# A change to a kernel

A Trainium2 kernel in raw Bass. Each change is traced through the code before it is run; then its result is given, and at the end why.

## The inputs

From the reference program:

~~~python
kernel_name = 'mk_decoder_postln_d1_seqx_r4_a7d312'
~~~

The reference program's inputs, by name, type and shape:

~~~text
x: float32 [16, 128, 256]
ctx_1024: float32 [16, 128, 256]
L0_attn_A: float32 [64, 64]
L0_attn_Bw: float32 [64, 256]
L0_attn_Bb: float32 [64]
L0_attn_Cw: float32 [256, 64]
L0_attn_Cb: float32 [256]
L0_attn_Dw: float32 [256, 256]
L0_attn_Db: float32 [256]
L0_attn_W_ih: float32 [384, 256]
L0_attn_b_ih: float32 [384]
L0_attn_W_hh: float32 [384, 128]
L0_attn_b_hh: float32 [384]
L0_attn_proj_w: float32 [256, 128]
L0_attn_proj_b: float32 [256]
L0_attn_gate_w: float32 [2, 256]
L0_attn_gate_b: float32 [2]
L0_xattn_Wq: float32 [256, 256]
L0_xattn_Wk: float32 [256, 256]
L0_xattn_Wv: float32 [256, 256]
L0_ffn_gate_w: float32 [256, 8]
L0_ffn_gate_b: float32 [8]
L0_ffn_w1: float32 [8, 256, 1024]
L0_ffn_b1: float32 [8, 1024]
L0_ffn_w2: float32 [8, 1024, 256]
L0_ffn_b2: float32 [8, 256]
~~~

## The kernel

This version passes the check below. Parts that the changes do not touch are left out, as marked.

~~~python
from contextlib import ExitStack
import concourse.bass as bass
from concourse import mybir
F32 = mybir.dt.float32
U32 = mybir.dt.uint32
F16 = mybir.dt.float16
BF16 = mybir.dt.bfloat16
ALU = mybir.AluOpType
ACT = mybir.ActivationFunctionType
AX = mybir.AxisListType
B, N, D = 16, 128, 256
SSM, RNN = 64, 128
FF, E = 1024, 8
S = B * N
CAP = int(1.25 * S / E)
CT = -(-CAP // 128)
P = 128
ST = P // B
TILES = S // P
CH = 2 * ST
CHUNKS = N // CH
HD = D // P
FK = FF // P
EPS = 1e-5
Q_UP, K_UP, V_UP = 2.0 ** 7, 2.0 ** 12, 2.0 ** 12
TINY = 1e-24
PAIRS = ((0, 0), (1, 0), (0, 1))
W_UP = 2.0 ** 11
V_STEP = 12
RET_DOWN = 2.0 ** -8
CC = {}
# ... lines 32 to 37 left out
CW = _at
def mk_decoder_kernel(nc, xtok, xT, ctxT, consts, AbE, BwT, CwE, DwT, W_ihT, b_rows, bsel, iota, W_hhT, projT,
                      gateT, gate_b, WqT, WkT, WvT, rgwT, rgb, w1, b1, w2, b2, out):
    x2_d = nc.dram_tensor("x2_d", (S, D), F32, kind="Internal").ap()
    ybuf = nc.dram_tensor("ybuf", (2 * S, D), F32, kind="Internal").ap()
    with ExitStack() as ctx:
        def sb(name, shape, dt=F32):
            return ctx.enter_context(nc.sbuf_tensor(name, shape, dt))
        def sem(name):
            return ctx.enter_context(nc.semaphore(name))
        cst = sb("cst", [P, CW])
        def con(name):
            return cst[:, CC[name][0]:CC[name][1]]
# ... lines 51 to 92 left out
        def view(a, at, *dims):
            w = 1
            for d_ in dims:
                w *= d_
            ap = a[:, at:at + w]
            return ap if len(dims) == 1 else ap.rearrange("p (a b) -> p a b", a=dims[0])
# ... lines 99 to 102 left out
        kp = [sb(f"kp{i}", [P, HD, S], F16) for i in range(2)]
# ... lines 104 to 110 left out
        und = sb("und", [P, 3])
# ... lines 112 to 121 left out
        x1R = sb("x1R", [P, HD, 2 * P])
        tm = sb("tm", [P, 4, 2 * P])
        wsq = tm[:, 0:HD, :]
        qr = sb("qr", [P, HD, 2 * P])
        qp = [sb(f"qp{i}", [P, HD, B, CH], F16) for i in range(2)]
        ret = sb("ret", [P, B, CH])
        rp = [sb(f"rp{i}", [P, B, CH], F16) for i in range(2)]
        sT = sb("sT", [P, HD, 2 * P])
# ... lines 130 to 181 left out
        def quarter(a1, a2, p):
            return a1[:, :, p * FF // 2:(p + 1) * FF // 2] if p < 2 else a2[:, (p - 2) * FK // 2:(p - 1) * FK // 2, :]
# ... lines 184 to 198 left out
        bank = [ctx.enter_context(nc.psum_tensor(f"bank{i}", [P, 512], F32)) for i in range(8)]
        RZ = bank[0:2]
        NS = bank[2:4]
        FB = bank[4]
        QB = bank[5]
        TB = bank[6]
        SC = bank[7]
        NW = 2 * ST * B
# ... lines 207 to 216 left out
        def ev(ap):
            return ap.rearrange("p (c two) -> p c two", two=2)[:, :, 0]
        def od(ap):
            return ap.rearrange("p (c two) -> p c two", two=2)[:, :, 1]
        def h_of(j, s):
            return od(hist[j][:, s * 2 * B:(s + 1) * 2 * B])
        def prev(j, s):
            return (j, s - 1) if s else (1 - j, ST - 1)
        def halves(bk):
            return bk[:, 0:2 * (P + E)].rearrange("p (h c) -> p h c", h=2)[:, :, 0:P]
        xT_d = xT.rearrange("(h p) c -> p h c", p=P)
# ... lines 228 to 232 left out
        def _(sp):
            def load_in(k, j, first=False):
                if not first:
                    sp.wait_ge(q["in_done"], k - 1)
                sp.dma_start(xin_t[j][:], xT_d[:, :, bass.ts(k, P)]).then_inc(q[f"xin{j}"], 16)
            def load_fin(k, j, first=False):
                if not first:
                    sp.wait_ge(q["fuse_b"], k - 1)
                sp.dma_start(xfin_t[j][:], xT_d[:, :, bass.ts(k, P)]).then_inc(q[f"xfin{j}"], 16)
                sp.dma_start(xres[j][:], xtok[bass.ts(k, P), :]).then_inc(q[f"xres{j}"], 16)
# ... lines 243 to 273 left out
            def store_x2(c):
                sp.wait_ge(q["x2_ready"], 2 * c + 3)
                sp.dma_start(x2_d[bass.ds(2 * c * P, 2 * P), :].rearrange("(k p) d -> p k d", p=P), x2[:, bass.ds(2 * c, 2), :]).then_inc(q["x2_st"], 16)
            def inputs(g):
                load_in(2 * g + 2, 0)
                load_fin(2 * g + 2, 0)
                load_in(2 * g + 3, 1)
                load_fin(2 * g + 3, 1)
# ... lines 282 to 307 left out
        def _(pool):
            def rot_k(i):
                pool.wait_ge(q["k_mul"], 4 * (i + 1))
                pool.tensor_tensor(kT[:, 0, bass.ts(i, 512)], ktm[:, 0, :], ktm[:, 1, :], ALU.subtract).then_inc(q["k_rot"], 1)
                pool.tensor_tensor(kT[:, 1, bass.ts(i, 512)], ktm[:, 2, :], ktm[:, 3, :], ALU.add).then_inc(q["k_rot"], 1)
            def rstd(var, eps, out_, ready, done, scratch, n):
                pool.wait_ge(var, n)
                pool.tensor_tensor(scratch[0], scratch[1], epst[:, 0:scratch[0].shape[-1]], ALU.add).then_inc(eps, 1)
                pool.wait_ge(eps, n)
                pool.tensor_tensor(out_, scratch[0], mhalf[:, 0:scratch[0].shape[-1]], ALU.pow).then_inc(done, 1)
            def rstd_1(n):
                rstd(q["var1"], q["eps1"], rs1[:], None, q["rstd1"], (ve1[:], mv1[:, 1:2]), n + 1)
            def rot_q(c):
                for h, op in enumerate((ALU.subtract, ALU.add)):
                    pool.wait_ge(q["qmul_ready"], 2 * c + h + 1)
                    pool.tensor_tensor(qr[:, h, :], tm[:, 2 * h, :], tm[:, 2 * h + 1, :], op).then_inc(q["qr_ready"], 1)
            def q_low(c):
                for h in range(HD):
                    pool.wait_ge(q["qh_ready"], 2 * c + h + 1)
                    pool.tensor_tensor(qp[1][:, h].rearrange("p b t -> p t b"), qr[:, h, :].rearrange("p (t b) -> p t b", b=B),
                                       qp[0][:, h].rearrange("p b t -> p t b"), ALU.subtract).then_inc(q["ql_ready"], 1)
            def ret_low(c):
                pool.wait_ge(q["rh_ready"], c + 1)
                pool.tensor_tensor(rp[1][:], ret[:], rp[0][:], ALU.subtract).then_inc(q["rl_ready"], 1)
            def rstd_2(c):
                rstd(q["var2"], q["eps2"], rs2[:], None, q["rstd2"], (ve2[:], mv2[:, :, 1]), c + 1)
            def iteration(g, A, M):
                if A:
                    rstd_1(2 * g - 2)
                    rstd_1(2 * g - 1)
                if M:
                    ret_low(g - 2)
                if A:
                    rot_q(g - 1)
                if M:
                    rstd_2(g - 2)
                if A:
                    q_low(g - 1)
            pool.memset(ones[:], 1.0).then_inc(q["init_p"], 1)
            pool.memset(mhalf[:], -0.5).then_inc(q["init_p"], 1)
            pool.memset(epst[:], EPS).then_inc(q["init_p"], 1)
            pool.wait_ge(q["init_v"], INIT_V)
            pool.wait_ge(q["init_p"], INIT_P)
            for i in range(8):
                pool.dma_start(ybuf[i * 4 * P:(i + 1) * 4 * P, :].rearrange("(k p) d -> p k d", p=P),
                               zero[:].unsqueeze(1).to_broadcast([P, 4, D])).then_inc(q["zrow"], 16)
            for i in range(4):
                rot_k(i)
            pool.wait_ge(q["nrm_done"], 1)
            pool.tensor_tensor(inv[:], nrm[:], mhalf[:], ALU.pow).then_inc(q["inv_done"], 1)
            iteration(0, False, False)
            iteration(1, True, False)
            with pool.Fori(2, CHUNKS) as g:
                iteration(g, True, True)
            rstd_1(TILES - 2)
            rstd_1(TILES - 1)
            ret_low(CHUNKS - 2)
            rot_q(CHUNKS - 1)
            rstd_2(CHUNKS - 2)
            q_low(CHUNKS - 1)
            ret_low(CHUNKS - 1)
            rstd_2(CHUNKS - 1)
            for j in range(2):
                w = slice(j * TILES, (j + 1) * TILES)
                pool.wait_ge(q["hi1_ready"], j + 1)
                pool.tensor_tensor(hit[:, w, :], hi1[:, w, :], con("tok").unsqueeze(2).to_broadcast([P, TILES, E * CT]),
                                   ALU.mult).then_inc(q["hit_ready"], 1)
            def norms(e):
                pool.wait_ge(q["wnrm_ready"], 2 * e + 2)
                pool.tensor_tensor(winv[e % 2][:], wnrm[e % 2][:], mhalf[:, 0:2], ALU.pow).then_inc(q["winv_ready"], 1)
            norms(0)
            pool.wait_ge(q["x2_st"], 16 * CHUNKS)
            pool.wait_ge(q["gix_ready"], 1)
            def slots(e):
                for c in range(CT):
                    yield c, min(P, CAP - c * P), slice(e * CT + c, e * CT + c + 1)
            def gather(e):
                if e >= 2:
                    pool.wait_ge(q["xtr_ready"], e - 1)
                for c, m, col in slots(e):
                    pool.indirect_dma_start(
                        xe[e % 2][0:m, c, :], None, x2_d[:, :], bass.IndirectOffsetOnAxis(ap=gix[0:m, col], axis=0),
                        bounds_check=S - 1, oob_is_err=False).then_inc(q[f"xe{e % 2}"], 16)
            def scatter(e):
                pool.wait_ge(q["yt_ready"], 2 * e + 2)
                for c, m, col in slots(e):
                    pool.indirect_dma_start(
                        ybuf[:, :], bass.IndirectOffsetOnAxis(ap=six[0:m, col], axis=0), yt[e % 2][0:m, c, :], None,
                        bounds_check=2 * S - 1, oob_is_err=False).then_inc(q[f"yst{e % 2}"], 16)
# ... lines 397 to 408 left out
            def first_choice(c):
                pool.wait_ge(q["c_w"], c + 1)
                if c >= 2:
                    pool.wait_ge(q["c_b"], 2 * c - 3)
                pool.tensor_tensor(ca[2 * c % 4], yg[c][:, 0, :], x2[:, 2 * c, :], ALU.add).then_inc(q["c_even"], 1)
            def rstd_3(c):
                pool.wait_ge(q["var3"], c + 1)
                pool.tensor_tensor(ng3[:, c, :], zero[:, 0:2], mv3[:, c, :, 0], ALU.subtract).then_inc(q["neg3"], 1)
                pool.tensor_tensor(ve3[:], mv3[:, c, :, 1], epst[:, 0:2], ALU.add).then_inc(q["eps3"], 1)
                pool.wait_ge(q["eps3"], c + 1)
                pool.tensor_tensor(rs3[:, c, :], ve3[:], mhalf[:, 0:2], ALU.pow).then_inc(q["pow3"], 1)
                pool.wait_ge(q["neg3"], c + 1)
                pool.wait_ge(q["pow3"], c + 1)
                pool.tensor_tensor(nm3[:, c, :], ng3[:, c, :], rs3[:, c, :], ALU.mult).then_inc(q["rstd3"], 1)
# ... lines 423 to 428 left out
        def _(act):
            def rec(g, j, s):
                t = CH * g + ST * j + s
                act.wait_ge(q["rz_ready"], t + 1)
                nc.scalar.activation(od(rzb[:]), RZ[j][:, s * 2 * B:(s + 1) * 2 * B], ACT.Sigmoid).then_inc(q["r_ready"], 1)
                nc.scalar.activation(sgb[:], RZ[j][0:SSM, NW + s * B:NW + (s + 1) * B], ACT.Sigmoid).then_inc(q["sg_ready"], 1)
                act.wait_ge(q["npre_ready"], t + 1)
                nc.scalar.activation(od(nb[:]), od(ub[:]), ACT.Tanh).then_inc(q["n_ready"], 1)
            def gates(n):
                act.wait_ge(q["fin_ready"], n + 1)
                for i in range(2):
                    nc.scalar.activation(gxs[:, i:i + 1], TB[:, i:i + 1], ACT.Sigmoid, bias=gb[:, i:i + 1]).then_inc(q["gx_ready"], 1)
            def x1T_copy(c):
                act.wait_ge(q["x1tr_ready"], c + 1)
                for h in range(HD):
                    nc.scalar.copy(x1T[:, h, :], TB[:, h * 256:(h + 1) * 256]).then_inc(q["x1T_ready"], 1)
            def x1R_copy(c, first=False):
                act.wait_ge(q["x1T_ready"], 2 * c + 2)
                if not first:
                    act.wait_ge(q["res_ready"], 2 * c)
                nc.scalar.copy(x1R[:], x1T[:]).then_inc(q["x1R_ready"], 1)
            def q_high(c):
                for h in range(HD):
                    act.wait_ge(q["qr_ready"], 2 * c + h + 1)
                    nc.scalar.copy(qp[0][:, h].rearrange("p b t -> p t b"),
                                   qr[:, h, :].rearrange("p (t b) -> p t b", b=B)).then_inc(q["qh_ready"], 1)
            def ret_high(c):
                act.wait_ge(q["ret_ready"], c + 1)
                nc.scalar.copy(rp[0][:], ret[:]).then_inc(q["rh_ready"], 1)
            def w_square(i):
                if i == 0:
                    act.wait_ge(q["w_k"], 16)
                    act.wait_ge(q["w_att"], 32)
                else:
                    act.wait_ge(q["wsqs"], i)
                nc.scalar.activation(wsq, (wq, wk, wv)[i][:], ACT.Square, accum_out=sq[:, i:i + 1]).then_inc(q["wsqs"], 1)
            def v_out(b):
                act.wait_ge(q["v_mm"], b + 1)
                nc.scalar.copy(vt[:, b, :], QB[:, 0:D]).then_inc(q["v_copy"], 1)
            def k_high(i):
                act.wait_ge(q["k_rot"], 8)
                nc.scalar.activation(kp[0][:, i // 4, bass.ts(i % 4, 512)], kT[:, i // 4, bass.ts(i % 4, 512)], ACT.Copy,
                                     scale=scl[:, 1:2]).then_inc(q["kv_hi"], 1)
            def v_high(i):
                act.wait_ge(q["v_copy"], 2 * i + 2)
                nc.scalar.activation(vp[0][:, 2 * i:2 * i + 2, :], vt[:, 2 * i:2 * i + 2, :], ACT.Copy,
                                     scale=scl[:, 2:3]).then_inc(q["kv_hi"], 1)
            def iteration(g, A, M):
                for s in range(CH):
                    rec(g, s // ST, s % ST)
                    if A and s == 1:
# ... lines 480 to 488 left out
                    if A and s == 14:
                        q_high(g - 1)
                    if not A and 8 <= s < 11:
                        w_square(s - 8)
                    if not A and s >= V_STEP:
                        v_out(s - V_STEP)
                    if A and not M:
                        if s + CH - V_STEP < B:
                            v_out(s + CH - V_STEP)
                        if s == 0:
                            act.wait_ge(q["scl_done"], 1)
                        if s < 8:
                            k_high(s)
                        elif s < 12:
                            v_high(2 * s - 16)
                            v_high(2 * s - 15)
            act.wait_ge(q["init_v"], INIT_V)
            act.wait_ge(q["init_p"], INIT_P)
            act.wait_ge(q["w_rec"], 16 * 4)
            iteration(0, False, False)
            iteration(1, True, False)
            with act.Fori(2, CHUNKS) as g:
                iteration(g, True, True)
            gates(TILES - 1)
            ret_high(CHUNKS - 2)
            x1T_copy(CHUNKS - 1)
            x1R_copy(CHUNKS - 1)
            q_high(CHUNKS - 1)
            def squares(e, j, i):
                for p in range(4):
                    if p % 2 == 0:
                        act.wait_ge(q[f"w{p // 2 + 1}l{j}"], 16 * i + 16)
                    src = quarter(w1t[j], w2t[j], p)
                    if p > 1 or not (isinstance(e, int) and e == 0):
                        act.wait_ge(q["wsq_ready"], 5 * e + max(p - 1, 0))
                    nc.scalar.activation(wjunk[p % 2].rearrange("p (a b) -> p a b", a=src.shape[1]), src, ACT.Square,
                                         accum_out=wsum2[j][:, p // 2, p % 2:p % 2 + 1]).then_inc(q["wsq_ready"], 1)
                act.wait_ge(q["wsq_ready"], 5 * e + 3)
                nc.scalar.activation(wjunk[0][:, 0:FK], b1t[:, bass.ds(e * FK, FK)], ACT.Square,
                                     accum_out=wsum2[j][:, 0, 2:3]).then_inc(q["wsq_ready"], 1)
            def w_high(e, j, p):
                if p == 0:
                    act.wait_ge(q["wscl_ready"], 4 * e + 1)
                nc.scalar.activation(quarter(w1p[j][0], w2p[j][0], p), quarter(w1t[j], w2t[j], p), ACT.Copy,
                                     scale=wscl[j][:, p // 2:p // 2 + 1]).then_inc(q["w_hi"], 1)
            def exponentials(part, a, b):
                act.wait_ge(q["rt"], RT_EXP[part])
                nc.scalar.activation(pe_[:, a:b, :], pe_[:, a:b, :], ACT.Exp).then_inc(q["ract"], 1)
            exponentials(0, 0, TILES - 2)
            ret_high(CHUNKS - 1)
            act.wait_ge(q["w_late"], 80)
            squares(0, 0, 0)
            squares(1, 1, 0)
            exponentials(1, TILES - 2, TILES)
            def rows_high(e, j):
                act.wait_ge(q["xtr_ready"], e + 1)
                for h in range(HD):
                    nc.scalar.copy(xp[j][0][:, h, :], bank[h][:, 0:CAP]).then_inc(q["xhi_ready"], 1)
            def hidden(e, j, f):
                act.wait_ge(q["h_mm"], FK * e + f + 1)
                if f == 0:
                    act.wait_ge(q["wscl_ready"], 4 * e + 4)
                if f >= 4:
                    act.wait_ge(q["h_lo"], FK * e + f - 3)
                nc.scalar.activation(h32[:, f % 4, :], bank[2 + f % 4][:, 0:CAP], ACT.Relu,
                                     bias=b1s[j][:, f:f + 1]).then_inc(q["h32_ready"], 1)
            def expert(i, j):
                e = 2 * i + j
                last = isinstance(e, int) and e == E - 1
                for f in range(FK):
# ... lines 559 to 580 left out
            def weighted(c):
                act.wait_ge(q[f"yl{c}"], 32)
                nc.scalar.activation(yg[c][:, 0, :], yg[c][:, 0, :], ACT.Copy, scale=wt[:, 0, 2 * c:2 * c + 1]).then_inc(q["c_w"], 1)
# ... lines 584 to 596 left out
        def _(pe):
            def mm(out_, lhsT, rhs, start=True, stop=True):
                return nc.tensor.matmul(out_, lhsT, rhs, start=start, stop=stop, skip_group_check=True)
            def in_a(n, j):
                pe.wait_ge(q[f"xin{j}"], 16 * ((n - j) // 2 + 1) if isinstance(n, int) else 8 * n + (16 - 8 * j))
                mm(RZ[j][:, 0:NW], bzq[:, 0:RNN], bst[:, 0:NW], True, False)
                mm(NS[j][:, 0:NW], bzq[:, 0:RNN], bst[:, NW:2 * NW], True, False)
                in_half(j, 0)
            def in_half(j, h):
                for i in range(3):
                    if i < 2:
                        o = RZ[j][:, 0:NW].rearrange("p (s i b) -> p i s b", i=2, b=B)[:, i]
                    else:
                        o = NS[j][:, 0:NW].rearrange("p (s b two) -> p two s b", two=2, b=B)[:, 1]
                    mm(o, wih[:, h, i * RNN:(i + 1) * RNN], xin_t[j][:, h, :].rearrange("p (s b) -> p s b", b=B), False, False)
                return mm(RZ[j][0:SSM, NW:NW + P], bw[:, h, :], xin_t[j][:, h, :], False, False)
            def in_b(j):
                in_half(j, 1).then_inc(q["in_done"], 1)
            def rec(g, j, s):
                t = CH * g + ST * j + s
                pj, ps = prev(j, s)
                rz = [RZ[j][:, s * 32 + i * 16:s * 32 + (i + 1) * 16] for i in range(2)]
                hn = ev(NS[j][:, s * 32:s * 32 + 32])
                def parts(i, h, n):
                    for k in range(n):
                        last = mm((rz + [hn])[i], whp[k][:, i * RNN:(i + 1) * RNN], h, False, False)
                    return last
                pe.wait_ge(q["hs_done"], t + 1)
                mm(RZ[j][0:SSM, NW + s * B:NW + (s + 1) * B], at_w[:], hsb[pj][:, ps * B:(ps + 1) * B], False, False)
                pe.wait_ge(q["h1_done"], t + 1)
                parts(0, od(h1[:]), 3)
# ... lines 628 to 633 left out
            def fin_a(n, j):
                pe.wait_ge(q[f"xfin{j}"], 16 * ((n - j) // 2 + 1) if isinstance(n, int) else 8 * n + (16 - 8 * j))
                if not isinstance(n, int) or n >= 1:
                    pe.wait_ge(q["fuse_b"], n)
                mm(FB[:, 0:D], hsb[j][:], cwe[:], True, False)
                mm(FB[:, 0:D], xfin_t[j][:, 0, :], dw[:, 0, :], False, False)
                mm(FB[:, D:2 * D], ones16[:], bzq[:, RNN:RNN + D], False, False)
            def fin_b(n, j):
                mm(FB[:, 0:D], xfin_t[j][:, 1, :], dw[:, 1, :], False, True)
                mm(FB[:, D:2 * D], od(hist[j][:]), pw[:], False, True)
                for h in range(HD):
                    last = mm(TB[:, 0:2], xfin_t[j][:, h, :], gw[:, h, :], h == 0, h == 1)
                last.then_inc(q["fin_ready"], 1)
            def x1_tr(c):
                pe.wait_ge(q["x1_ready"], 2 * c + 2)
                for j in range(2):
                    for h in range(HD):
                        last = nc.tensor.transpose(TB[:, h * 256 + j * P:h * 256 + (j + 1) * P], x1[j][:, h * P:(h + 1) * P], ident)
                last.then_inc(q["x1tr_ready"], 1)
            def q_proj(c, o):
                if o == 0:
                    pe.wait_ge(q["x1T_ready"], 2 * c + 2)
                for h in range(HD):
                    last = mm(TB[:, o * 256:(o + 1) * 256], wq[:, h, o * P:(o + 1) * P], x1T[:, h, :], h == 0, h == 1)
                if o == 1:
                    last.then_inc(q["q_ready"], 1)
            def scores(c, part):
                if part == 0:
                    pe.wait_ge(q["x2_ready"], 2 * c + 1)
                    pe.wait_ge(q["ql_ready"], 2 * c + 2)
                for b in range(part * B // 2, (part + 1) * B // 2):
                    for i, (x, y, h) in enumerate((x, y, h) for x, y in PAIRS for h in range(HD)):
                        last = mm(SC[:, b * CH:(b + 1) * CH], kp[x][:, h, b * N:(b + 1) * N], qp[y][:, h, b, :], i == 0, i == 5)
                if part == 1:
                    last.then_inc(q["sc_ready"], 1)
            def mix(c, part):
                if part == 0:
                    pe.wait_ge(q["rl_ready"], c + 1)
                for b in range(part * B // 2, (part + 1) * B // 2):
                    for h in range(HD):
                        for i, (x, y) in enumerate(PAIRS):
                            last = mm(QB[:, h * 256:(h + 1) * 256].rearrange("p (t b) -> p t b", b=B)[:, :, b],
                                      vp[x][:, b, h * P:(h + 1) * P], rp[y][:, b, :], i == 0, i == 2)
                if part == 1:
                    last.then_inc(q["pv_ready"], 1)
            def back(c):
                pe.wait_ge(q["res_ready"], 2 * c + 2)
                for j, bk in enumerate((QB, SC)):
                    for h in range(HD):
                        last = mm(bk[:, h * P:h * P + P + E], sT[:, h, j * P:(j + 1) * P], rgi[:, h, :], h == 0, h == 1)
                last.then_inc(q["back_ready"], 1)
            def k_mm(u):
                i, o = u // 2, u % 2
                pe.wait_ge(q[f"ctx_load{i}"], 16)
                if i >= 1:
                    pe.wait_ge(q["k_mul"], 4 * i - 2 + 2 * o)
                for h in range(HD):
                    last = mm((QB, SC)[o][:], wk[:, h, o * P:(o + 1) * P], ctxb[:, h, bass.ts(i, 512)], h == 0, h == 1)
                last.then_inc(q["k_mm"], 1)
            def v_mm(b):
                if b == 0:
                    pe.wait_ge(q["k_mul"], 16)
                else:
                    pe.wait_ge(q["v_copy"], b)
                for h in range(HD):
                    last = mm(QB[:, 0:D], ctxb[:, h, b * N:(b + 1) * N], wv[:, h, :], h == 0, h == 1)
                last.then_inc(q["v_mm"], 1)
            def sums():
                pe.wait_ge(q["wsqs"], 3)
                pe.wait_ge(q["cstat"], 2)
                pe.wait_ge(q["w_late"], 80)
                mm(SC[:, 0:4], ones[:], sq[:, 0:4], True, False)
                mm(SC[:, 3:4], ones[:], sq[:, 4:5], False, True)
                for h in range(HD):
                    last = mm(SC[:, 8:8 + E], ones[:], rgw[:, h, :], h == 0, h == 1)
                last.then_inc(q["nsum"], 1)
            def iteration(g, A, M, has_next):
                for s in range(CH):
                    rec(g, s // ST, s % ST)
                    if A and s == 0:
# ... lines 714 to 755 left out
                    elif not M:
                        if s + CH - V_STEP < B:
                            v_mm(s + CH - V_STEP)
                        if s == 15:
                            pe.wait_ge(q["kv_lo"], 16)
# ... lines 761 to 766 left out
            in_b(0)
            pe.wait_ge(q["wsplit"], 4)
            iteration(0, False, False, True)
            iteration(1, True, False, True)
            with pe.Fori(2, CHUNKS - 1) as g:
                iteration(g, True, True, True)
            iteration(CHUNKS - 1, True, True, False)
            c = CHUNKS - 1
            pe.wait_ge(q["hs_done"], N + 1)
            pe.wait_ge(q["h2_done"], N + 1)
            fin_a(TILES - 1, 1)
            pe.wait_ge(q["gx_ready"], 2 * TILES - 2)
            fin_b(TILES - 1, 1)
            scores(c - 1, 0)
            scores(c - 1, 1)
            pe.wait_ge(q["gx_ready"], 2 * TILES)
            x1_tr(c)
            mix(c - 1, 0)
            mix(c - 1, 1)
            q_proj(c, 0)
            q_proj(c, 1)
            back(c - 1)
            scores(c, 0)
            scores(c, 1)
            mix(c, 0)
            mix(c, 1)
            back(c)
            pe.wait_ge(q["rt"], RT_CUM)
            flat = [x[:].rearrange("p e k -> p (e k)") for x in (pre, msk, suf)]
            for i, name in enumerate(("le", "diag", "lt")):
                last = mm(bank[0][:, 0:E * TILES], con(name), flat[i], i == 0, i == 2)
            last.then_inc(q["rmm"], 1)
            def norms(e, j, bk=1):
                pe.wait_ge(q["wsq_ready"], 5 * e + 5)
                mm(bank[bk][:, 384:390], ones[:], wsum2[j][:].rearrange("p w k -> p (w k)")).then_inc(q["wnsum"], 1)
            norms(0, 0, 6)
            ps = bank[1]
            for n in range(2 * TILES):
                if n % TILES == 0:
                    pe.wait_ge(q["hit_ready"], n // TILES + 1)
                if n % 8 == 0:
                    pe.wait_ge(q["ix_ready"], n // 8 + 1)
                mm(ps[:, 0:E * CT], lo1[:, n, :], hit[:, n, :], n == 0, False)
                if n >= TILES:
                    last = mm(ps[:, 64:64 + E * CT], lo1[:, n, :], hi1[:, n, :], False, n == 2 * TILES - 1)
            last.then_inc(q["imm"], 1)
            def rows_T(e, j, i, free=True):
                pe.wait_ge(q[f"xe{j}"], 16 * CT * (i + 1))
                if free:
                    pe.wait_ge(q["yt_ready"], 2 * e - 4)
                if not (isinstance(e, int) and e == 0):
                    pe.wait_ge(q["wnrm_ready"], 2 * e + 1)
                for c in range(CT):
                    m = min(P, CAP - c * P)
                    for h in range(HD):
                        last = nc.tensor.transpose(bank[h][:, c * P:c * P + m], xe[j][0:m, c, h * P:(h + 1) * P], ident[0:m, 0:m])
                last.then_inc(q["xtr_ready"], 1)
            def hidden(e, j, f):
                if f >= 4:
                    pe.wait_ge(q["h32_ready"], FK * e + f - 3)
                if f % 4 == 0:
                    pe.wait_ge(q["w_lo"], 4 * e + f // 4 + 1)
                for h in range(HD):
                    for n, (a, b) in enumerate(PAIRS):
                        last = mm(bank[2 + f % 4][:, 0:CAP], w1p[j][a][:, h, f * P:(f + 1) * P], xp[j][b][:, h, :],
                                  h == n == 0, h == 1 and n == 2)
                last.then_inc(q["h_mm"], 1)
            def results_T(e):
                pe.wait_ge(q["yT_ready"], 2 * e + 2)
                for c in range(CT):
                    m = min(P, CAP - c * P)
                    for h in range(HD):
                        w = c * D + h * P
                        last = nc.tensor.transpose(bank[w // 512][0:m, w % 512:w % 512 + P], yT[:, h, c * P:c * P + m], ident)
                last.then_inc(q["ytr_ready"], 1)
# ... lines 842 to 881 left out
        def _(dve):
            def rec(g, j, s):
# ... lines 884 to 886 left out
                dve.wait_ge(q["r_ready"], t + 1)
                nc.vector.tensor_tensor_scan(ub[:], rzb[:, 0:2 * B], NS[j][:, s * 32:s * 32 + 32], 0.0,
                                             ALU.mult, ALU.add).then_inc(q["npre_ready"], 1)
                nc.vector.tensor_scalar(ev(mb[:]), od(rzb[:, 2 * B:4 * B]), -1.0, 1.0, ALU.mult, ALU.add)
# ... lines 891 to 898 left out
                dve.wait_ge(q["hist_done"], t + 1)
                nc.vector.tensor_tensor(h2[:], h_of(j, s), od(h1[:]), ALU.subtract).then_inc(q["h2_done"], 1)
            def fuse(n, j, part):
                if part == 0:
                    dve.wait_ge(q["gx_ready"], 2 * n + 2)
                    dve.wait_ge(q[f"xres{j}"], 16 * ((n - j) // 2 + 1) if isinstance(n, int) else 8 * n + (16 - 8 * j))
                    nc.vector.scalar_tensor_tensor(s1a[:], FB[:, 0:D], gxs[:, 0:1], xres[j][:], ALU.mult, ALU.add).then_inc(q["fuse_a"], 1)
                else:
                    dve.wait_ge(q["fuse_a"], n + 1)
                    nc.vector.scalar_tensor_tensor(s1b[:], FB[:, D:2 * D], gxs[:, 1:2], s1a[:], ALU.mult, ALU.add).then_inc(q["fuse_b"], 1)
            def stats_1(n):
                dve.wait_ge(q["fuse_b"], n + 1)
                nc.vector.bn_stats(st1[:], s1b[:]).then_inc(q["stat1"], 1)
                dve.wait_ge(q["init_v"], INIT_V)
                dve.wait_ge(q["stat1"], n + 1)
                nc.vector.bn_aggr(mv1[:], st1[:]).then_inc(q["var1"], 1)
            def norm_1(n, j):
                dve.wait_ge(q["rstd1"], n + 1)
                nc.vector.tensor_scalar(x1[j][:], s1b[:], mv1[:, 0:1], rs1[:], ALU.subtract, ALU.mult).then_inc(q["x1_ready"], 1)
            def rotate(c, h):
                dve.wait_ge(q["q_ready"], c + 1)
                for i, (half, w) in enumerate(((0, 0), (1, 1)) if h == 0 else ((1, 0), (0, 1))):
                    tab = cq[:, bass.ds(c * CH + w * N, CH)].unsqueeze(2).to_broadcast([P, CH, B])
                    last = nc.vector.tensor_tensor(tm[:, 2 * h + i, :].rearrange("p (t b) -> p t b", b=B),
                                                   TB[:, half * 256:(half + 1) * 256].rearrange("p (t b) -> p t b", b=B), tab, ALU.mult)
                last.then_inc(q["qmul_ready"], 1)
            def decay(c):
                dve.wait_ge(q["sc_ready"], c + 1)
                m = con("mask")[:, bass.ts(c, CH)].unsqueeze(1).to_broadcast([P, B, CH])
                nc.vector.tensor_tensor(ret[:], SC[:, 0:B * CH].rearrange("p (b t) -> p b t", t=CH), m,
                                        ALU.mult).then_inc(q["ret_ready"], 1)
            def residual(c, h):
                if h == 0:
                    dve.wait_ge(q["x1R_ready"], c + 1)
                    dve.wait_ge(q["pv_ready"], c + 1)
                nc.vector.scalar_tensor_tensor(sT[:, h, :], QB[:, h * 256:(h + 1) * 256], und[:, 2:3], x1R[:, h, :],
                                               ALU.mult, ALU.add).then_inc(q["res_ready"], 1)
            def stats_2(c):
                dve.wait_ge(q["back_ready"], c + 1)
                for i, bk in enumerate((QB, SC)):
                    for h in range(HD):
                        last = nc.vector.bn_stats(st2[:, i, h, :], halves(bk)[:, h, :])
                last.then_inc(q["stat2"], 1)
            def var_2(c):
                dve.wait_ge(q["init_v"], INIT_V)
                dve.wait_ge(q["stat2"], c + 1)
                for i in range(2):
                    last = nc.vector.bn_aggr(mv2[:, i, :], st2[:, i, :, :])
                last.then_inc(q["var2"], 1)
            def logits(c, j):
                if j == 0:
                    dve.wait_ge(q["rstd2"], c + 1)
                bk = (QB, SC)[j]
                nc.vector.scalar_tensor_tensor(lg[:, bass.ds(2 * c + j, 1), :].rearrange("p o e -> p (o e)"), bk[:, P:P + E], rs2[:, j:j + 1],
                                               rgbt[:], ALU.mult, ALU.add).then_inc(q["lg_ready"], 1)
            def norm_2(c, j):
                bk = (QB, SC)[j]
                nc.vector.tensor_scalar(x2[:, bass.ds(2 * c + j, 1), :].rearrange("p o (h d) -> p (o h) d", h=HD), halves(bk), mv2[:, j, 0:1],
                                        rs2[:, j:j + 1], ALU.subtract, ALU.mult).then_inc(q["x2_ready"], 1)
            def k_rotate(u):
                i, o = u // 2, u % 2
                if u == 0:
                    dve.wait_ge(q["c_load"], 16)
                dve.wait_ge(q["k_mm"], u + 1)
                if i >= 1:
                    dve.wait_ge(q["k_rot"], 2 * i)
                for n, name in ((0, "cosk"), (3, "sink")) if o == 0 else ((2, "cosk"), (1, "sink")):
                    nc.vector.tensor_tensor(ktm[:, n, :].rearrange("p (b t) -> p b t", t=N),
                                            (QB, SC)[o][:].rearrange("p (b t) -> p b t", t=N),
                                            con(name).unsqueeze(1).to_broadcast([P, 4, N]), ALU.mult).then_inc(q["k_mul"], 1)
            def c_max(i):
                dve.wait_ge(q[f"ctx_load{i}"], 16)
                nc.vector.tensor_reduce(cmx[:, i * HD:(i + 1) * HD], ctxb[:, :, bass.ts(i, 512)], AX.X, ALU.max,
                                        apply_absolute_value=True).then_inc(q["cmax"], 1)
            def c_square():
                dve.wait_ge(q["cmax"], 4)
                nc.vector.tensor_reduce(cm1[:], cmx[:, 0:4 * HD].rearrange("p (i h) -> p h i", h=HD), AX.X, ALU.max).then_inc(q["cstat"], 1)
                dve.wait_ge(q["cstat"], 1)
                nc.vector.tensor_tensor(sq[:, 3:3 + HD], cm1[:], cm1[:], ALU.mult).then_inc(q["cstat"], 1)
            def norms():
                dve.wait_ge(q["nsum"], 1)
                for h in range(HD):
                    nc.vector.scalar_tensor_tensor(rgi[:, h, (1 - h) * P:(1 - h) * P + E], SC[:, 8:8 + E], -1.0 / D, rgw[:, h, :], ALU.mult, ALU.add)
                    last = nc.vector.tensor_copy(rgi[:, h, h * E:h * E + P], ident)
                last.then_inc(q["gcent"], 1)
                nc.vector.tensor_scalar(nrm[:], SC[:, 0:4], TINY, None, ALU.max).then_inc(q["nrm_done"], 1)
            def scales():
                dve.wait_ge(q["inv_done"], 1)
                nc.vector.tensor_scalar(scl[:, 0:1], inv[:, 0:1], Q_UP, None, ALU.mult)
                nc.vector.tensor_scalar(scl[:, 1:3], inv[:, 1:3], inv[:, 3:4], K_UP, ALU.mult, ALU.mult).then_inc(q["scl_done"], 1)
                dve.wait_ge(q["scl_done"], 1)
                nc.vector.tensor_scalar(cq[:], cst[:, CC["cosq"][0]:CC["sinq"][1]], scl[:, 0:1], None, ALU.mult).then_inc(q["scl_done"], 1)
                nc.vector.tensor_scalar(und[:, 0:1], scl[:, 0:1], scl[:, 1:2], scl[:, 2:3], ALU.mult, ALU.mult).then_inc(q["scl_done"], 1)
                dve.wait_ge(q["scl_done"], 3)
                nc.vector.reciprocal(und[:, 1:2], und[:, 0:1]).then_inc(q["scl_done"], 1)
                dve.wait_ge(q["scl_done"], 4)
                nc.vector.tensor_scalar(und[:, 2:3], und[:, 1:2], 1.0 / RET_DOWN, None, ALU.mult).then_inc(q["scl_done"], 1)
            def k_low(i):
                dve.wait_ge(q["kv_hi"], i + 1)
                w = bass.ts(i % 4, 512)
                nc.vector.scalar_tensor_tensor(kp[1][:, i // 4, w], kT[:, i // 4, w], scl[:, 1:2], kp[0][:, i // 4, w],
                                               ALU.mult, ALU.subtract).then_inc(q["kv_lo"], 1)
            def v_low(i):
                dve.wait_ge(q["kv_hi"], 8 + i + 1)
                w = slice(2 * i, 2 * i + 2)
                nc.vector.scalar_tensor_tensor(vp[1][:, w, :], vt[:, w, :], scl[:, 2:3], vp[0][:, w, :],
                                               ALU.mult, ALU.subtract).then_inc(q["kv_lo"], 1)
            def iteration(g, A, M):
                for s in range(CH):
# ... lines 1008 to 1069 left out
            dve.wait_ge(q["bsplit"], 1)
            nc.vector.tensor_tensor(bzr, bz[:], bzp[:], ALU.subtract).then_inc(q["bsplit"], 1)
            dve.wait_ge(q["wsplit"], 1)
            nc.vector.tensor_tensor(whr, whh[:], whp[0][:], ALU.subtract).then_inc(q["wsplit"], 1)
            dve.wait_ge(q["bsplit"], 2)
            nc.vector.tensor_copy(bzq[0:32, :], bzp[0:32, :])
            nc.vector.tensor_copy(bzq[32:64, :], bzr[32:64, :])
            nc.vector.tensor_copy(bzq[64:96, :], bzr[64:96, :]).then_inc(q["bsplit"], 1)
            dve.wait_ge(q["bsplit"], 3)
            nc.vector.tensor_tensor(bzq[64:96, :], bzr[64:96, :], bzq[64:96, :], ALU.subtract).then_inc(q["bsplit"], 1)
            dve.wait_ge(q["wsplit"], 2)
            nc.vector.tensor_copy(whp[1][:], whr).then_inc(q["wsplit"], 1)
            dve.wait_ge(q["wsplit"], 3)
            nc.vector.tensor_tensor(whp[2][:], whr, whp[1][:], ALU.subtract).then_inc(q["wsplit"], 1)
            dve.wait_ge(q["init_p"], INIT_P)
            nc.vector.memset(h1[:], 0.0).then_inc(q["h1_done"], 1)
            nc.vector.memset(h2[:], 0.0).then_inc(q["h2_done"], 1)
            nc.vector.memset(mb[:], 0.0).then_inc(q["hs_done"], 1)
            nc.vector.memset(st2[:], 0.0).then_inc(q["x2_ready"], 1)
            iteration(0, False, False)
            iteration(1, True, False)
            with dve.Fori(2, CHUNKS) as g:
                iteration(g, True, True)
            n, c = TILES - 1, CHUNKS - 1
            stats_1(n - 1)
            norm_1(n - 1, 0)
            fuse(n, 1, 0)
            fuse(n, 1, 1)
            decay(c - 1)
            stats_1(n)
            norm_1(n, 1)
            residual(c - 1, 0)
            residual(c - 1, 1)
            rotate(c, 0)
            rotate(c, 1)
            stats_2(c - 1)
            var_2(c - 1)
            for j in range(2):
                logits(c - 1, j)
                norm_2(c - 1, j)
            step = [0]
            def then(ins):
                step[0] += 1
                ins.then_inc(q["rt"], 1)
                dve.wait_ge(q["rt"], step[0])
            def soften(a, b, part):
                def bk(ap):
                    return ap.unsqueeze(2).to_broadcast([P, b - a, E])
                t = slice(a, b)
                dve.wait_ge(q["lg_ready"], b)
                then(nc.vector.tensor_reduce(mx[:, t], lg[:, t, :], AX.X, ALU.max))
                then(nc.vector.tensor_tensor(pe_[:, t, :], lg[:, t, :], bk(mx[:, t]), ALU.subtract))
                assert step[0] == RT_EXP[part], step[0]
                dve.wait_ge(q["ract"], part + 1)
                then(nc.vector.tensor_reduce(mx[:, t], pe_[:, t, :], AX.X, ALU.add))
                then(nc.vector.reciprocal(mx[:, t], mx[:, t]))
                then(nc.vector.tensor_tensor(pe_[:, t, :], pe_[:, t, :], bk(mx[:, t]), ALU.mult))
            def choose(a, b):
                for k in range(a, b):
                    last = nc.vector.max(top[:, k, :], pe_[:, k, :])
                then(last)
                for k in range(a, b):
                    last = nc.vector.max_index(topi[:, k, :], top[:, k, :], pe_[:, k, :])
                then(last)
            soften(0, TILES - 2, 0)
            decay(c)
            choose(0, TILES - 2)
            residual(c, 0)
            residual(c, 1)
            stats_2(c)
            var_2(c)
            logits(c, 0)
            logits(c, 1)
            soften(TILES - 2, TILES, 1)
            choose(TILES - 2, TILES)
            then(nc.vector.tensor_copy(topf[:], topi[:, :, 0:2]))
            for j in range(2):
                last = nc.vector.tensor_tensor(oh[j][:], topf[:, :, j].unsqueeze(1).to_broadcast([P, E, TILES]),
                                               con("iota").unsqueeze(2).to_broadcast([P, E, TILES]), ALU.is_equal)
            then(last)
            then(nc.vector.tensor_tensor(msk[:], oh[0][:], oh[1][:], ALU.add))
            then(nc.vector.tensor_tensor_scan(cum[:].rearrange("p e k -> p (e k)"), con("keep"), msk[:].rearrange("p e k -> p (e k)"),
                                              0.0, ALU.mult, ALU.add))
            nc.vector.tensor_tensor(pre[:], cum[:], msk[:], ALU.subtract)
            then(nc.vector.tensor_tensor(suf[:], cum[:, :, TILES - 1:TILES].to_broadcast([P, E, TILES]), cum[:], ALU.subtract))
            assert step[0] == RT_CUM, step[0]
            norm_2(c, 0)
            norm_2(c, 1)
            dve.wait_ge(q["rmm"], 1)
            R = bank[0][:, 0:E * TILES].rearrange("p (e k) -> p e k", k=TILES)
# ... lines 1160 to 1170 left out
            then(nc.vector.tensor_copy(lo[:], slu[:]))
            nc.vector.tensor_tensor(hi[:], slf[:], lo[:], ALU.subtract).then_inc(q["hi_ready"], 1)
            dve.wait_ge(q["hi_ready"], 1)
            for j in range(2):
# ... lines 1175 to 1178 left out
            for n in range(0, 2 * TILES, 8):
                nc.vector.tensor_tensor(lo1[:, n:n + 8, :], flat_lo[:, n:n + 8].unsqueeze(2).to_broadcast([P, 8, P]),
                                        iota16[:, 0:P].unsqueeze(1).to_broadcast([P, 8, P]), ALU.is_equal).then_inc(q["ix_ready"], 1)
            def norms(e, j, bk=1):
                dve.wait_ge(q["wnsum"], e + 1)
                nc.vector.tensor_reduce(wtot[j][:], bank[bk][:, 384:390].rearrange("p (w k) -> p w k", w=2), AX.X, ALU.add).then_inc(q["wnrm_ready"], 1)
                dve.wait_ge(q["wnrm_ready"], 2 * e + 1)
                nc.vector.tensor_scalar(wnrm[j][:], wtot[j][:], TINY, None, ALU.max).then_inc(q["wnrm_ready"], 1)
            def scales(e, j):
                dve.wait_ge(q["winv_ready"], e + 1)
                nc.vector.tensor_scalar(wscl[j][:], winv[j][:], W_UP, None, ALU.mult).then_inc(q["wscl_ready"], 1)
                dve.wait_ge(q["wscl_ready"], 4 * e + 1)
                nc.vector.tensor_scalar(b1s[j][:], b1t[:, bass.ds(e * FK, FK)], wscl[j][:, 0:1], None, ALU.mult).then_inc(q["wscl_ready"], 1)
                nc.vector.tensor_tensor(wprod[j][:], wscl[j][:, 0:1], wscl[j][:, 1:2], ALU.mult).then_inc(q["wscl_ready"], 1)
                dve.wait_ge(q["wscl_ready"], 4 * e + 3)
                nc.vector.reciprocal(wund[j][:], wprod[j][:]).then_inc(q["wscl_ready"], 1)
            def w_low(e, j, p):
                dve.wait_ge(q["w_hi"], 4 * e + p + 1)
                nc.vector.scalar_tensor_tensor(quarter(w1p[j][1], w2p[j][1], p), quarter(w1t[j], w2t[j], p), wscl[j][:, p // 2:p // 2 + 1],
                                               quarter(w1p[j][0], w2p[j][0], p), ALU.mult, ALU.subtract).then_inc(q["w_lo"], 1)
            norms(0, 0, 6)
            dve.wait_ge(q["imm"], 1)
# ... lines 1201 to 1213 left out
            def rows_low(e, j):
                for h in range(HD):
                    dve.wait_ge(q["xhi_ready"], 2 * e + h + 1)
                    nc.vector.tensor_tensor(xp[j][1][:, h, :], bank[h][:, 0:CAP], xp[j][0][:, h, :], ALU.subtract).then_inc(q["xlo_ready"], 1)
            def h_high(e, f):
                dve.wait_ge(q["h32_ready"], FK * e + f + 1)
                nc.vector.tensor_copy(hp[0][:, f, :], h32[:, f % 4, :]).then_inc(q["h_hi"], 1)
            def h_low(e, f):
                dve.wait_ge(q["h_hi"], FK * e + f + 1)
                nc.vector.tensor_tensor(hp[1][:, f, :], h32[:, f % 4, :], hp[0][:, f, :], ALU.subtract).then_inc(q["h_lo"], 1)
            def results(e, j, stored):
                dve.wait_ge(q["ytr_ready"], e + 1)
                if stored is not None:
                    dve.wait_ge(q[f"yst{j}"], stored)
                nc.vector.tensor_copy(yt[j][:, 0:2, :], bank[0][:].rearrange("p (c d) -> p c d", c=2)).then_inc(q["yt_ready"], 1)
                nc.vector.tensor_copy(yt[j][0:CAP - 2 * P, 2, :], bank[1][0:CAP - 2 * P, 0:D]).then_inc(q["yt_ready"], 1)
# ... lines 1230 to 1263 left out
            for c in range(CHUNKS):
# ... lines 1265 to 1267 left out
                for i in range(2):
                    k = 2 * c + i
                    dve.wait_ge(q["c_odd" if i else "c_even"], c + 1)
                    if c >= 2:
                        dve.wait_ge(q["o_ready"], c - 1)
# ... lines 1273 to 1282 left out
INIT_V, INIT_P = 10, 3
RT_EXP = (2, 9)
RT_CUM = 19
def _constants():
# ... lines 1287 to 1289 left out
    def put(name, a):
        c[:a.shape[0], CC[name][0]:CC[name][1]] = a
# ... lines 1292 to 1308 left out
    put("slot0", np.tile(np.repeat(np.arange(E) * CT * P - 1.0, TILES), (P, 1)))
    put("keep", np.tile(np.tile((np.arange(TILES) > 0).astype(f), E), (P, 1)))
    put("iota", np.tile(np.arange(E, dtype=f), (P, 1)))
    put("tok", np.arange(TILES)[None, :] * P + np.arange(P)[:, None] + 1.0)
    return c
def _bias_selection():
    import numpy as np
    sel = np.zeros((3, 32, 512), np.float16)
    rz = sel[:, :, 0:256].reshape(3, 32, ST, 2, B)
    rz[:, 0, :, 0], rz[:, 3, :, 0], rz[:, 1, :, 1], rz[:, 4, :, 1] = 1, 1, 1, 1
    hn = sel[:, :, 256:].reshape(3, 32, ST, B, 2)
    hn[:, 5, :, :, 0], hn[:, 2, :, :, 1] = 1, 1
    return sel.reshape(3 * 32, 512)
def kernel(**inputs):
# ... lines 1323 to 1331 left out
    arrays = {
# ... lines 1333 to 1343 left out
        "iota": np.tile(np.concatenate([np.arange(P), np.arange(E * CT) * P]).astype(np.float16), (P, 1)),
# ... lines 1345 to 1360 left out
    for name, v in arrays.items():
        v = np.ascontiguousarray(v)
        feeds[f"in_{name}"] = v
        args.append(nc.dram_tensor(f"in_{name}", v.shape, mybir.dt.from_np(v.dtype), kind="ExternalInput").ap())
    args.append(nc.dram_tensor("out_tok", (S, D), F32, kind="ExternalOutput").ap())
# ... lines 1366 to 1370 left out
~~~

## The check

Each version is built for the chip and then run in the instruction-level simulator with its race detector on. The run must end, and the outputs must be finite and agree with the reference within bounds. A version can fail by a data race, a semaphore race, a deadlock, NaN or inf, wrong values, a read of memory that it has not written, or a refusal by the build. The simulator fills memory that was never written with NaN and refuses most reads of bytes that still belong to an earlier tile.

## Change 1, to the kernel above

~~~diff
--- before.py
+++ after.py
@@ -364,8 +364,6 @@
             ret_low(CHUNKS - 2)
             rot_q(CHUNKS - 1)
             rstd_2(CHUNKS - 2)
-            q_low(CHUNKS - 1)
-            ret_low(CHUNKS - 1)
             rstd_2(CHUNKS - 1)
             for j in range(2):
                 w = slice(j * TILES, (j + 1) * TILES)
@@ -534,9 +532,9 @@
             def exponentials(part, a, b):
                 act.wait_ge(q["rt"], RT_EXP[part])
                 nc.scalar.activation(pe_[:, a:b, :], pe_[:, a:b, :], ACT.Exp).then_inc(q["ract"], 1)
-            exponentials(0, 0, TILES - 2)
             ret_high(CHUNKS - 1)
             act.wait_ge(q["w_late"], 80)
+            exponentials(0, 0, TILES - 2)
             squares(0, 0, 0)
             squares(1, 1, 0)
             exponentials(1, TILES - 2, TILES)
@@ -657,22 +655,25 @@
                     last = mm(TB[:, o * 256:(o + 1) * 256], wq[:, h, o * P:(o + 1) * P], x1T[:, h, :], h == 0, h == 1)
                 if o == 1:
                     last.then_inc(q["q_ready"], 1)
-            def scores(c, part):
+            def scores(c, part, drain=False):
+                bk = NS[0] if drain else SC
+                if part == 0 and not drain:
+                    pe.wait_ge(q["x2_ready"], 2 * c + 1)
                 if part == 0:
-                    pe.wait_ge(q["x2_ready"], 2 * c + 1)
                     pe.wait_ge(q["ql_ready"], 2 * c + 2)
                 for b in range(part * B // 2, (part + 1) * B // 2):
                     for i, (x, y, h) in enumerate((x, y, h) for x, y in PAIRS for h in range(HD)):
-                        last = mm(SC[:, b * CH:(b + 1) * CH], kp[x][:, h, b * N:(b + 1) * N], qp[y][:, h, b, :], i == 0, i == 5)
+                        last = mm(bk[:, b * CH:(b + 1) * CH], kp[x][:, h, b * N:(b + 1) * N], qp[y][:, h, b, :], i == 0, i == 5)
                 if part == 1:
                     last.then_inc(q["sc_ready"], 1)
-            def mix(c, part):
+            def mix(c, part, drain=False):
+                bk = NS[1] if drain else QB
                 if part == 0:
                     pe.wait_ge(q["rl_ready"], c + 1)
                 for b in range(part * B // 2, (part + 1) * B // 2):
                     for h in range(HD):
                         for i, (x, y) in enumerate(PAIRS):
-                            last = mm(QB[:, h * 256:(h + 1) * 256].rearrange("p (t b) -> p t b", b=B)[:, :, b],
+                            last = mm(bk[:, h * 256:(h + 1) * 256].rearrange("p (t b) -> p t b", b=B)[:, :, b],
                                       vp[x][:, b, h * P:(h + 1) * P], rp[y][:, b, :], i == 0, i == 2)
                 if part == 1:
                     last.then_inc(q["pv_ready"], 1)
@@ -782,14 +783,15 @@
             pe.wait_ge(q["gx_ready"], 2 * TILES)
             x1_tr(c)
             mix(c - 1, 0)
-            mix(c - 1, 1)
             q_proj(c, 0)
             q_proj(c, 1)
+            mix(c - 1, 1)
+            scores(c, 0, True)
+            scores(c, 1, True)
             back(c - 1)
-            scores(c, 0)
-            scores(c, 1)
-            mix(c, 0)
-            mix(c, 1)
+            mix(c, 0, True)
+            mix(c, 1, True)
+            pe.wait_ge(q["x2_ready"], 2 * c + 1)
             back(c)
             pe.wait_ge(q["rt"], RT_CUM)
             flat = [x[:].rearrange("p e k -> p (e k)") for x in (pre, msk, suf)]
@@ -922,16 +924,24 @@
                     last = nc.vector.tensor_tensor(tm[:, 2 * h + i, :].rearrange("p (t b) -> p t b", b=B),
                                                    TB[:, half * 256:(half + 1) * 256].rearrange("p (t b) -> p t b", b=B), tab, ALU.mult)
                 last.then_inc(q["qmul_ready"], 1)
-            def decay(c):
+            def q_low(c):
+                for h in range(HD):
+                    dve.wait_ge(q["qh_ready"], 2 * c + h + 1)
+                    nc.vector.tensor_tensor(qp[1][:, h].rearrange("p b t -> p t b"), qr[:, h, :].rearrange("p (t b) -> p t b", b=B),
+                                            qp[0][:, h].rearrange("p b t -> p t b"), ALU.subtract).then_inc(q["ql_ready"], 1)
+            def ret_low(c):
+                dve.wait_ge(q["rh_ready"], c + 1)
+                nc.vector.tensor_tensor(rp[1][:], ret[:], rp[0][:], ALU.subtract).then_inc(q["rl_ready"], 1)
+            def decay(c, bk=SC):
                 dve.wait_ge(q["sc_ready"], c + 1)
                 m = con("mask")[:, bass.ts(c, CH)].unsqueeze(1).to_broadcast([P, B, CH])
-                nc.vector.tensor_tensor(ret[:], SC[:, 0:B * CH].rearrange("p (b t) -> p b t", t=CH), m,
+                nc.vector.tensor_tensor(ret[:], bk[:, 0:B * CH].rearrange("p (b t) -> p b t", t=CH), m,
                                         ALU.mult).then_inc(q["ret_ready"], 1)
-            def residual(c, h):
+            def residual(c, h, bk=QB):
                 if h == 0:
                     dve.wait_ge(q["x1R_ready"], c + 1)
                     dve.wait_ge(q["pv_ready"], c + 1)
-                nc.vector.scalar_tensor_tensor(sT[:, h, :], QB[:, h * 256:(h + 1) * 256], und[:, 2:3], x1R[:, h, :],
+                nc.vector.scalar_tensor_tensor(sT[:, h, :], bk[:, h * 256:(h + 1) * 256], und[:, 2:3], x1R[:, h, :],
                                                ALU.mult, ALU.add).then_inc(q["res_ready"], 1)
             def stats_2(c):
                 dve.wait_ge(q["back_ready"], c + 1)
@@ -1098,15 +1108,11 @@
             decay(c - 1)
             stats_1(n)
             norm_1(n, 1)
+            rotate(c, 0)
+            rotate(c, 1)
+            q_low(c)
             residual(c - 1, 0)
             residual(c - 1, 1)
-            rotate(c, 0)
-            rotate(c, 1)
-            stats_2(c - 1)
-            var_2(c - 1)
-            for j in range(2):
-                logits(c - 1, j)
-                norm_2(c - 1, j)
             step = [0]
             def then(ins):
                 step[0] += 1
@@ -1131,11 +1137,17 @@
                 for k in range(a, b):
                     last = nc.vector.max_index(topi[:, k, :], top[:, k, :], pe_[:, k, :])
                 then(last)
+            decay(c, NS[0])
+            ret_low(c)
+            stats_2(c - 1)
+            var_2(c - 1)
+            for j in range(2):
+                logits(c - 1, j)
+                norm_2(c - 1, j)
             soften(0, TILES - 2, 0)
-            decay(c)
+            residual(c, 0, NS[1])
+            residual(c, 1, NS[1])
             choose(0, TILES - 2)
-            residual(c, 0)
-            residual(c, 1)
             stats_2(c)
             var_2(c)
             logits(c, 0)
~~~

### Trace

1. The diff, hunk by hunk.
 - Pool tail: `q_low(CHUNKS - 1)` and `ret_low(CHUNKS - 1)` are removed (qp[1], rp[1], `ql_ready`, `rl_ready`).
 - ACT tail: `exponentials(0, ...)` moves behind `ret_high(CHUNKS - 1)` and the `w_late` wait (pe_, rp[0], `ract`, `rh_ready`).
 - PE helpers: `scores` and `mix` gain `drain`, selecting NS[0] (bank 2) and NS[1] (bank 3) in place of SC and QB; `scores` skips the `x2_ready` wait when draining.
 - PE tail: `mix(c - 1, 1)` goes behind both `q_proj` calls, `scores(c, ., True)` goes before `back(c - 1)`, and an `x2_ready` wait of 2c+1 is put before `back(c)`.
 - DVE helpers: `q_low` and `ret_low` appear; `decay` and `residual` take a bank.
 - DVE tail, first part: `rotate(c, 0/1)` and `q_low(c)` go before `residual(c - 1, 0/1)`; stats_2 to norm_2 of c-1 move later.
 - DVE tail, second part: `decay(c, NS[0])`, `ret_low(c)`, the moved block of c-1, then soften, `residual(c, ., NS[1])`, choose.

2. Notation: CH = 2 * (128/16) = 16, CHUNKS = 128/16 = 8, TILES = 16. In the tails c = 7 and n = 15. The loop bodies are partly left out, but the printed Pool `iteration` does `ret_low(g - 2)` under M and `rot_q(g - 1)` under A, so its loop ends at g = 7 with ret chunk 5 and q chunk 6. Chunk 6's ret and chunk 7's q belong to the tails on every engine, as the printed tail calls show.

3. Pool tail, first hunk. What remains is rstd_1(14), rstd_1(15), ret_low(6), rot_q(7), rstd_2(6), rstd_2(7). `rot_q(7)` waits `qmul_ready` 15 and 16, which `rotate(7, 0)` and `rotate(7, 1)` on DVE give. `rstd_2(6)` waits `var2` 7 from `var_2(6)`. Who now supplies `ql_ready` 15 and 16 and `rl_ready` 8? The new DVE `q_low(c)` and `ret_low(c)` increment those semaphores, so the counts are complete if both are reached. Their operands qr, qp, ret and rp are SBUF tensors, which VectorE may read and write.

4. ACT tail. The printed order before the definitions is `gates(TILES - 1)`, `ret_high(CHUNKS - 2)`, `x1T_copy(CHUNKS - 1)`, `x1R_copy(CHUNKS - 1)`, `q_high(CHUNKS - 1)`. No hunk touches these calls. After them come `ret_high(7)`, the `w_late` wait and `exponentials(0, ...)`. `ret_high(7)` waits `ret_ready` 8 from `decay(7)`, which DVE now issues before soften, so this swap by itself does not oppose the DVE order.

5. PE tail up to the first new wait. `scores(6, ...)` keeps its `x2_ready` 13 and `ql_ready` 14 waits. `x1_tr(7)` waits `x1_ready` 16, which `norm_1(15, 1)` gives. `mix(6, 0)` waits `rl_ready` 7 from Pool's `ret_low(6)`. `q_proj(7, 0)` waits `x1T_ready` 16 from `x1T_copy(7)`; `q_proj(7, 1)` raises `q_ready` to 8. `mix(6, 1)` then raises `pv_ready` to 7. It writes QB while q_proj writes TB, so moving it crosses no bank. PE next stands at `ql_ready` 16 in `scores(7, 0, True)`.

6. Does `rotate(7)` overwrite tm before Pool's `rot_q(6)` has read it, now that `residual(6)` no longer comes first? `rotate` waits `q_ready` 8. That comes from a PE stream that already passed `ql_ready` 14 for `scores(6, 0)`. Those increments come from `q_low(6)`, which follows `qh_ready` from `q_high(6)`, which waits `qr_ready` 14, the completion of both `rot_q(6)` instructions. The chain closes this.

7. DVE tail, run by hand. `stats_1(14)`, `norm_1(14, 0)`, the fuse pair, `decay(6)`, `stats_1(15)` and `norm_1(15, 1)` have their suppliers in step 5's chain, in Pool's rstd_1 calls, in ACT's gates, in SP's `load_fin` and on DVE itself. `rotate(7, 0)` and `rotate(7, 1)` pass on `q_ready` 8. Pool's `rot_q(7)` then raises `qr_ready` to 16. Next is `q_low(7)` with `dve.wait_ge(q["qh_ready"], 2 * c + h + 1)`: value 15 for h = 0.

8. Who raises `qh_ready` to 15? The only printed increment is in `q_high`, `.then_inc(q["qh_ready"], 1)`, two per chunk. Chunks 0 to 6 give 14, so the fifteenth must come from `q_high(CHUNKS - 1)` in ACT's tail. On ACT that call stands behind `x1R_copy(CHUNKS - 1)`. Can ACT get past that call?

9. `x1R_copy(7)` runs with `first=False`: `act.wait_ge(q["x1T_ready"], 2 * c + 2)`, value 16, met by the two preceding copies; then `act.wait_ge(q["res_ready"], 2 * c)`, value 14. `res_ready` is raised once per `residual(c, h)`. Chunks 0 to 5 give 12. Values 13 and 14 come from `residual(6, 0)` and `residual(6, 1)`. The wait guards x1R, which `residual(6)` still reads.

10. Where are those two residuals? In the new DVE tail they are `residual(c - 1, 0)` and `residual(c - 1, 1)`, on the lines directly after `q_low(c)`. DVE stands at `q_low(7)` waiting for `qh_ready` 15, so it never issues them. ACT stands at `res_ready` 14 and never issues `q_high(7)`. This is a two-engine cycle. The Trainium skill says VectorE and ScalarE queues are strict FIFO, so neither engine can reach past its blocked instruction. In the old order the residuals preceded the rotates, with the q low half on Pool, so ACT was released.

11. Could another copy of either increment break the cycle? The full DVE iteration body is left out. A `residual(6)` inside it would need ret of chunk 6 mixed, but `decay(6)` is printed in the DVE tail before the residuals, and `mix(6)` in the PE tail. So `residual(6)` belongs to the tail alone, and the printed counts agree with that. `q_high(7)` needs `qr_ready` 16 from Pool's tail, so it is not in the loop either.

12. The remaining engines stop too. PE waits on `ql_ready` 16, which `q_low(7)` would supply. Pool waits on `var2` 7, which `var_2(6)` would supply behind the blocked DVE instruction. The new NS[0] and NS[1] uses, the missing `x2_ready` wait in drained `scores`, and the two engines that increment `ql_ready` all lie beyond this point: drained `scores` needs `ql_ready` 16, so no access to the reused banks occurs before the stop.

13. Weighing: the cycle between DVE `q_low(7)` (`qh_ready` 15) and ACT `x1R_copy(7)` (`res_ready` 14) does not depend on timing and precedes every new bank access. Any doubt about NS reuse or the later reordering ranks below it. The forecast is that the run will not end: a deadlock in the drain.

Verdict before the run: it deadlocks (chance of passing: 3 in 100).

### Result

The version deadlocked.

~~~text
DeadlockException: Deadlock detected!
simulate(): machine quiescent with 53 timeline(s) still parked — deadlock:
  core 0 I-1045: parked on SemWait { wait: SyncWait { sync_type: semaphore, id: 170, ant_name: Some("res_ready"), wait_mode: sem_ge_imm, wait_value: Some(14), wait_reg: None }, receive_overhead_ns: 8 }
  core 0 I-170: parked on SemWait { wait: SyncWait { sync_type: semaphore, id: 177, ant_name: Some("x2_ready"), wait_mode: sem_ge_imm, wait_value: Some(15), wait_reg: None }, receive_overhead_ns: 0 }
  core 0 I-354: parked on SemWait { wait: SyncWait { sync_type: semaphore, id: 173, ant_name: Some("var2"), wait_mode: sem_ge_imm, wait_value: Some(7), wait_reg: None }, receive_overhead_ns: 35 }
  core 0 I-3603: parked on SemWait { wait: SyncWait { sync_type: semaphore, id: 164, ant_name: Some("ql_ready"), wait_mode: sem_ge_imm, wait_value: Some(16), wait_reg: None }, receive_overhead_ns: 29 }
[cut]
~~~

## Trying a fix

Step 10 found this cycle. In the message, I-1045 at `res_ready` 14 is ACT's `x1R_copy(7)`, I-3603 at `ql_ready` 16 is PE's drained `scores`, I-354 at `var2` 7 is Pool's `rstd_2(6)`, and I-170 at `x2_ready` 15 is the store of chunk 6; the DVE line is cut.

~~~diff
--- before.py
+++ after.py
@@ -1111,7 +1111,7 @@
             rotate(c, 0)
             rotate(c, 1)
-            q_low(c)
             residual(c - 1, 0)
             residual(c - 1, 1)
+            q_low(c)
             step = [0]
             def then(ins):
~~~

`residual(6)` needs only `x1R_ready` 7 and `pv_ready` 7, which `mix(6, 1)` raises before PE waits for `ql_ready` 16. Its two increments release `x1R_copy(7)` and `q_high(7)`, so `q_low(7)` can run. All counts stay. The new risk is the untested drain behind it: banks 2 and 3, and the late `x2_ready` wait. Their printed uses are ordered by waits, and `ret_high(7)` precedes the exponentials, so passing is likely. Chance of passing: 90 in 100.

The patched version passed the check.

The run confirms that issuing `residual(c - 1, 0)` and `residual(c - 1, 1)` before `q_low(c)` lets the drain end with right values; the patched version was not run on a chip. The patch cures the fault. It gives up no overlap that could have happened: `q_low(7)` needs `q_high(7)`, which stands on ScalarE behind `x1R_copy(7)` and so behind both residuals in either order, and the drained `scores(7)` stands behind `mix(6, 1)` on PE in both versions. The rest of the change stays; no hunk was run alone.

## Why change 1 failed

The rule comes from the code's waits and from the Trainium skill's PSUM page: ScalarE and VectorE queues are strict FIFO, so an instruction that is needed elsewhere cannot pass a blocked one ahead of it. By it, a chip would hang on the unpatched version too (not run). Before the change the residuals preceded `rotate`, and Pool ran `q_low`, so VectorE never stood at a `qh_ready` wait with those residuals still behind it.

The trace in hindsight. The decisive steps are 8 to 10, and they hold; recounted, 7 × 2 = 14 and 6 × 2 = 12. Step 12 omits SP, parked on `x2_ready` 15, but its PE and Pool values match the message. Step 11 infers around the left-out DVE iteration body; the ScalarE wait parked at 14 agrees with it. The doubts set aside in steps 12 and 13, the NS[0] and NS[1] reuse and the dropped `x2_ready` wait, were not reached in the first run. The patched version keeps those lines and the simulator accepted them; that settles nothing about the chip.

To carry over. When a step is put ahead of older work on an in-order engine, list every wait that its producer's engine passes first, and check that none needs, directly or through other engines, the work now behind the moved step.
